# A change to a kernel

A Trainium2 kernel in raw Bass. Each change is traced through the code before it is run; then its result is given, and at the end why.

## The inputs

From the reference program:

~~~python
kernel_name = 'mk_adaln_ffn_d1_seqx_r4_f74301'
_drawn_inputs = setup_inputs
def setup_inputs(seed: int=0):
    np.random.seed(seed)
    _w = jnp.asarray
    def _rec_inputs():
        import jax
        import jax.numpy as jnp
        _rk = jax.random.key(seed)
        x = -1.394e-06 + 0.9999 * jax.random.normal(jax.random.fold_in(_rk, 1), (16, 256, 512), jnp.float32)
        _lenS = 256 - jax.random.randint(jax.random.fold_in(_rk, 7), (16,), 0, max(1, 256 // 4) + 1, jnp.int32)
        _lenS2 = 256 - jax.random.randint(jax.random.fold_in(_rk, 8), (16,), 0, max(1, 256 // 4) + 1, jnp.int32)
        cond_2048 = -0.00499425 + 1.0058 * jax.random.normal(jax.random.fold_in(_rk, 11), (16, 512), jnp.float32)
        return (x, cond_2048)
    x, cond_2048 = _rec_inputs()
    def _L0_cond_setup():
        import jax, jax.numpy as jnp
        import numpy as np
        B, T, D = (16, 128, 512)
        key = jax.random.key(seed)
        k0, k1, k2, k3 = jax.random.split(key, 4)
        scale = 1.0 / np.sqrt(D)
        return {'initial_state': jax.random.normal(k0, (B, D), jnp.float32), 'inputs': jax.random.normal(k1, (B, T, D), jnp.float32), 'W_ih': jax.random.normal(k2, (D, 3 * D), jnp.float32) * scale, 'W_hh': jax.random.normal(k3, (D, 3 * D), jnp.float32) * scale, 'b_ih': jnp.zeros((3 * D,), jnp.float32), 'b_hh': jnp.zeros((3 * D,), jnp.float32)}
    _L0_cond_all = _L0_cond_setup()
    _L0_cond_in = {k: v for k, v in _L0_cond_all.items() if k in ('W_ih', 'W_hh', 'b_ih', 'b_hh')}
    del _L0_cond_all
    def _L0_ffn_setup():
        import jax, jax.numpy as jnp
        import numpy as np
        IN_F, OUT_F = (512, 512)
        N_EXPERTS, RANK, TOP_K = (8, 128, 2)
        key = jax.random.key(seed)
        k_x, k_r, k_a, k_b = jax.random.split(key, 4)
        hidden_states = jax.random.normal(k_x, (4, 1024, IN_F), dtype=jnp.float32)
        router_w = jax.random.normal(k_r, (IN_F, N_EXPERTS), dtype=jnp.float32) * IN_F ** (-0.5)
        Wa = jax.random.normal(k_a, (N_EXPERTS, IN_F, RANK), dtype=jnp.float32) * IN_F ** (-0.5)
        Wb = jax.random.normal(k_b, (N_EXPERTS, RANK, OUT_F), dtype=jnp.float32) * RANK ** (-0.5)
        return {'hidden_states': hidden_states, 'router_w': router_w, 'Wa': Wa, 'Wb': Wb}
    _L0_ffn_all = _L0_ffn_setup()
    _L0_ffn_in = {k: v for k, v in _L0_ffn_all.items() if k in ('router_w', 'Wa', 'Wb')}
    del _L0_ffn_all
    return {'x': x, 'cond_2048': cond_2048, 'L0_cond_W_ih': _L0_cond_in['W_ih'], 'L0_cond_W_hh': _L0_cond_in['W_hh'], 'L0_cond_b_ih': _L0_cond_in['b_ih'], 'L0_cond_b_hh': _L0_cond_in['b_hh'], 'L0_ffn_router_w': _L0_ffn_in['router_w'], 'L0_ffn_Wa': _L0_ffn_in['Wa'], 'L0_ffn_Wb': _L0_ffn_in['Wb']}
def setup_inputs(seed=0):
    import zlib
    import numpy as np
    out = dict(_drawn_inputs(seed))
    spreads = {'L0_cond_b_ih': (0.0, 0.1), 'L0_cond_b_hh': (0.0, 0.1)}
    factors = {}
    for name, (base, spread) in spreads.items():
        noise = np.random.default_rng([zlib.crc32(name.encode()), seed]).standard_normal(out[name].shape)
        drawn = base * np.exp(spread * noise) if base else spread * noise
        out[name] = jnp.asarray(drawn.astype(out[name].dtype))
    for name, factor in factors.items():
        out[name] = (out[name] * factor).astype(out[name].dtype)
    return out
~~~

## The kernel

This version passes the check below. Parts that the changes do not touch are left out, as marked.

~~~python
from contextlib import ExitStack
import concourse.bass as bass
from concourse import mybir
F32 = mybir.dt.float32
F16 = mybir.dt.float16
U32 = mybir.dt.uint32
ALU = mybir.AluOpType
ACT = mybir.ActivationFunctionType
P = 128
PART_SCALE = 128.0
PROD_SCALE = PART_SCALE * PART_SCALE
TERMS = ((0, 0), (0, 1), (1, 0))
NORM_FLOOR = 1e-12
HN, RG, ZG = 0, 1, 2
def wait(eng, sem, value):
    if value > 0:
        eng.wait_ge(sem, value)
def gru_moe_kernel(nc, x, cond, W_ih, W_hh, b_ih, b_hh, router_w, Wa, Wb, out):
    B, T, D = x.shape
    NE, _, R = Wa.shape
    K = D // P
    S = P // B
    NB = T // S
    DOWN, UP, ADD = S + 4, S + 5, S + 5
    AHEAD = 3
    FIRST = 3
# ... lines 27 to 29 left out
    with ExitStack() as ctx:
        def sb(name, shape, dt=F32):
            return ctx.enter_context(nc.sbuf_tensor(name, shape, dt))
        def ps(name, shape):
            return ctx.enter_context(nc.psum_tensor(name, shape, F32))
        def sem(name):
            return ctx.enter_context(nc.semaphore(name))
# ... lines 37 to 46 left out
        win = sb("win", [P, 2, K, K, P], F16)
        wa = sb("wa", [P, 2, K, NE, R], F16)
        wb = sb("wb", [P, 2, NE, D], F16)
        rw = sb("rw", [P, 2, K, NE], F16)
        bias_h = sb("bias_h", [P, 3, P])
        bias_i = sb("bias_i", [P, 3, P])
        bias_s = sb("bias_s", [P, 3, P])
        bias_hi = sb("bias_hi", [P, 3, P], F16)
        bias_own = sb("bias_own", [P, 3, P], F16)
        bias_row = sb("bias_row", [P, 3, P], F16)
        scale_rows = sb("scale_rows", [P, K, 32], F16)
        low_row = sb("low_row", [P, 1])
        step_rows = sb("step_rows", [P, 2])
        bias_n = sb("bias_n", [P, 32])
        bias_n_turned = sb("bias_n_turned", [P, 32])
        bias_n_scaled = sb("bias_n_scaled", [P, K])
        ones = sb("ones", [P, 1])
# ... lines 64 to 68 left out
        XIN, XS = 5, 3
# ... lines 70 to 76 left out
        HB = 3
        st = sb("st", [P, K, 32], F16)
        hparts = sb("hparts", [P, HB, K, S, 32], F16)
# ... lines 80 to 105 left out
        y32 = sb("y32", [P, P])
# ... lines 107 to 109 left out
        gates = [ps(f"gates{i}", [P, 4 * P]) for i in range(2)]
        zbank = ps("zbank", [P, 4 * P])
        pairs = [ps(f"pairs{i}", [P, 4 * P]) for i in range(2)]
        nbank = ps("nbank", [P, 4 * P])
        ybank = ps("ybank", [P, 4 * P])
        obank = ps("obank", [P, 4 * P])
        LAST = T - DOWN
        last_y, last_o = [ybank, zbank], [obank] + pairs + gates
        first_banks = [obank, ybank, obank]
        def n_at(b, m):
            return (nbank, obank, zbank, nbank)[m] if b == 0 else nbank
        def y_at(m):
            return ybank if m < LAST else last_y[(m - LAST) % 2]
        def o_at(m):
            return obank if m < LAST else last_o[(m - LAST) % len(last_o)]
        consts_ready = sem("consts_ready")
        cond_loaded = sem("cond_loaded")
        bias_loaded = sem("bias_loaded")
        bias_step = sem("bias_step")
        whh_loaded = [sem(f"whh{k}_loaded") for k in range(K)]
        wih_loaded = [sem(f"wih{k}_loaded") for k in range(K)]
        wa_loaded, wb_loaded, rw_loaded = sem("wa_loaded"), sem("wb_loaded"), sem("rw_loaded")
        hi_split = sem("hi_split")
        win_hi_split = sem("win_hi_split")
        win_scaled = sem("win_scaled")
        win_split = sem("win_split")
# ... lines 136 to 147 left out
        seeded = sem("seeded")
        gi_done = sem("gi_done")
        gi_ready = sem("gi_ready")
        z_seeded = sem("z_seeded")
# ... lines 152 to 174 left out
        wt_ready = sem("wt_ready")
        comb_step = sem("comb_step")
        y_done = sem("y_done")
        yhi_ready = sem("yhi_ready")
        y32_ready = sem("y32_ready")
        ylo_ready = sem("ylo_ready")
        o_done = sem("o_done")
        acc_done = sem("acc_done")
        out_sent = sem("out_sent")
        N_CONST = 22
        SQ_STEPS, TOP_STEPS, RN_STEPS, COMB_STEPS = 2, 2, 2, 4
        SPLITS = []
        def split_ih(k):
            for g in range(2):
                src = wih32[:, k, g, :].rearrange("p (j c) -> p j c", j=K)
                parts = [wx[:, p, k, :, g * P:(g + 1) * P] for p in range(2)]
                SPLITS.append((wih_loaded[k], 16, src, parts[0], [(src, parts[0], parts[1])]))
# ... lines 192 to 196 left out
        def win_parts(k):
            rows = wih32[:, k, 2, :].rearrange("p (j m c) -> p j m c", m=K, c=32)
            return rows, [win[:, p, k, :, :].rearrange("p m (j c) -> p j m c", c=32) for p in range(2)]
        for k in range(K):
            split_ih(k)
        N_IH_SPLITS = len(SPLITS)
        for k in range(K):
            split_hh(k)
        N_GRU_SPLITS = len(SPLITS)
        def split_wb(e):
            src = wb32[:, e, :]
            SPLITS.append((wb_loaded, 16, src, wb[:, 0, e, :], [(src, wb[:, 0, e, :], wb[:, 1, e, :])]))
# ... lines 209 to 214 left out
        LATE = 2
        SPLITS.append((rw_loaded, 16 * K, rw32[:, :, :], rw[:, 0, :, :],
                       [(rw32[:, :, :], rw[:, 0, :, :], rw[:, 1, :, :])]))
        N_RW_SPLITS = len(SPLITS)
# ... lines 219 to 224 left out
                wa_split_at[NE // 2] = len(SPLITS)
            for e in range(half * NE // 2, (half + 1) * NE // 2):
                split_wb(e)
                wb_split_at[e] = len(SPLITS)
        def splits_before(n):
            return sum(len(SPLITS[i][4]) for i in range(n))
        X_AT = 6
        def past(n):
            return n // S % HB
        block = ctx.enter_context(nc.Block())
        @block.sync
        def _(sp):
            def load_x(b):
                wait(sp, acc_done, (b - XIN) * NE + 1)
                loaded = first_loaded[b] if b < FIRST else xin_loaded[b % 2]
                sp.dma_start(xin[:, b % XIN, :], x_blocks[b]).then_inc(loaded, 16)
            def turn_x(b):
                sp.wait_ge(xlo_ready, b + 1)
                wait(sp, pair_done, S // 2 * (b - XS + 1))
                wait(sp, gi_done, K * (b - XS + 1))
                for part in range(2):
                    sp.dma_start_transpose(xs[:, b % XS, part, :, :], xh[:, b % 2, part, :]).then_inc(x_turned[b % 2], 16)
            def store(f):
                sp.wait_ge(acc_done, (f + 1) * NE)
                sp.dma_start(out_blocks[f], outb[:, :]).then_inc(out_sent, 16)
            def load_hh(k):
                for j in range(K):
                    d0 = j * P + k * 32
                    sp.dma_start(whh32[32 * j:32 * j + 32, k, :, :, :].rearrange("p g j c -> p (g j c)"),
                                 W_hh[d0:d0 + 32, :]).then_inc(whh_loaded[k], 16)
            def load_wa(k):
                for j in range(K):
                    d0 = j * P + k * 32
                    sp.dma_start(wa32[k][32 * j:32 * j + 32, :, :],
                                 Wa[:, d0:d0 + 32, :].rearrange("e p r -> p e r")).then_inc(wa_loaded, 16)
            load_x(0)
            sp.wait_ge(consts_ready, 2)
            for j in range(K):
                sp.dma_start(cond_sb[32 * j:32 * j + B, :], cond[:, j * P:(j + 1) * P]).then_inc(cond_loaded, 16)
                for tile, vector in ((bias_h, b_hh), (bias_i, b_ih)):
                    sp.dma_start(tile[32 * j:32 * j + 2, :, :],
                                 vector.rearrange("(o g j c) -> j o g c", o=1, g=3, j=K)[j].broadcast_to([2, 3, P])
                                 ).then_inc(bias_loaded, 16)
                n0 = 2 * D + j * P
                sp.dma_start(bias_n[32 * j:32 * j + K, :], b_ih[n0:n0 + P].rearrange("(m c) -> m c", c=32)
                             ).then_inc(bias_loaded, 16)
            load_x(1)
            for k in range(K):
                load_hh(k)
            load_x(2)
            for k in range(K):
                sp.dma_start(rw32[:, k, :], router_w.rearrange("(j k c) e -> k j c e", j=K, k=K)[k]
                             ).then_inc(rw_loaded, 16)
            sp.wait_ge(weights_split, splits_before(N_IH_SPLITS))
            sp.wait_ge(win_split, K)
            sp.dma_start(wb32, Wb.rearrange("e r n -> r e n")).then_inc(wb_loaded, 16)
            load_wa(0)
            load_wa(1)
            load_x(3)
            sp.wait_ge(weights_split, splits_before(N_GRU_SPLITS))
            load_wa(2)
            load_wa(3)
            for i in range(NB + 2):
                if i >= 2:
                    store(i - 2)
                if i + 4 < NB:
                    load_x(i + 4)
                if i + 3 < NB:
                    turn_x(i + 3)
            sp.wait_ge(out_sent, 16 * NB)
        @block.gpsimd
        def _(pool):
# ... lines 297 to 327 left out
            def split_x(b, half, n):
                of = slice(half * D // 2, (half + 1) * D // 2)
                pool.wait_ge(xhi_ready, b + 1)
                pool.wait_ge(x_scaled, b - 2)
                pool.wait_ge(both_parts_ready, 2 * (n + 2))
                low = nc.gpsimd.tensor_tensor(xh[:, b % 2, 1, of], x128[:, of], xh[:, b % 2, 0, of], ALU.subtract)
                if half:
                    low.then_inc(xlo_ready, 1)
            def fold_squares(f, n):
                pool.wait_ge(sq_ready, f + 1)
                if n < T:
                    pool.wait_ge(both_parts_ready, 2 * (n + 2))
                nc.gpsimd.tensor_tensor(sq2[:, :], sq[:, 0:2 * P], sq[:, 2 * P:4 * P], ALU.add).then_inc(sq_step, 1)
            def add_squares(f, n):
                pool.wait_ge(sq_step, f * SQ_STEPS + 1)
                wait(pool, logits_done, f)
                if n < T:
                    pool.wait_ge(both_parts_ready, 2 * (n + 2))
                nc.gpsimd.tensor_tensor(sqs[:, :], sq2[:, 0:P], sq2[:, P:2 * P], ALU.add).then_inc(sq_step, 1)
            def low_y(m):
                pool.wait_ge(yhi_ready, m + 1)
                pool.wait_ge(y32_ready, m + 1)
                wait(pool, o_done, m - 1)
                nc.gpsimd.tensor_tensor(y[:, m % 2, 1, :], y32[:, :], y[:, m % 2, 0, :], ALU.subtract
                                        ).then_inc(ylo_ready, 1)
            def invert_norm(f):
                r0, most = f * RN_STEPS, NORM_FLOOR * PROD_SCALE
                pool.wait_ge(router_read, f + 1)
                nc.gpsimd.tensor_scalar(normf[:, :], router[:, NE:NE + 1], PROD_SCALE, most * most, ALU.mult, ALU.max
                                        ).then_inc(rnorm_step, 1)
                pool.wait_ge(rnorm_step, r0 + 1)
                wait(pool, wt_ready, f)
                nc.gpsimd.tensor_tensor(rnorm[:, :], normf[:, :], root_pow[:, :], ALU.pow).then_inc(rnorm_step, 1)
            def gaps(f):
                pool.wait_ge(top_step, f * TOP_STEPS + 1)
                wait(pool, wt_ready, f)
                nc.gpsimd.tensor_tensor(gap[:, 0:1], top[:, 0:1], top[:, 1:2], ALU.subtract).then_inc(gap_ready, 1)
                nc.gpsimd.tensor_tensor(gap[:, 1:2], top[:, 1:2], top[:, 0:1], ALU.subtract).then_inc(gap_ready, 1)
                pool.wait_ge(top_step, (f + 1) * TOP_STEPS)
                nc.gpsimd.tensor_copy(top_no[:, :], top_at[:, :]).then_inc(gap_ready, 1)
            def combine(f):
                c0 = f * COMB_STEPS
                pool.wait_ge(wt_ready, f + 1)
                nc.gpsimd.tensor_scalar(wts[:, :], wt[:, :], 1 / PROD_SCALE, None, ALU.mult).then_inc(comb_step, 1)
                pool.wait_ge(comb_step, c0 + 1)
                pool.wait_ge(gap_ready, 3 * (f + 1))
                for t in range(2):
                    nc.gpsimd.tensor_scalar(pick[:, t, :], expert_no[:, :], top_no[:, t:t + 1], wts[:, t:t + 1],
                                            ALU.is_equal, ALU.mult).then_inc(comb_step, 1)
                pool.wait_ge(comb_step, c0 + 3)
                wait(pool, acc_done, f * NE)
                nc.gpsimd.tensor_tensor(comb[:, :], pick[:, 0, :], pick[:, 1, :], ALU.add).then_inc(comb_step, 1)
            for k in range(K):
                split_win(k)
            def beside(n):
                i, s = n // S, n % S
                if s == 1 and 1 <= i:
                    fold_squares(i - 1, n)
                if s == 2 and 1 <= i:
                    add_squares(i - 1, n)
                if s == X_AT + 1 and i + 3 < NB:
                    split_x(i + 3, 0, n)
                if s == 0 and 1 <= i and i + 2 < NB:
                    split_x(i + 2, 1, n)
                if 0 <= n - DOWN:
                    low_y(n - DOWN)
                if s == 3 and 1 <= i:
                    invert_norm(i - 1)
                    gaps(i - 1)
                if s == 4 and 1 <= i:
                    combine(i - 1)
            def last_experts():
                fold_squares(NB - 1, T)
                add_squares(NB - 1, T)
                for m in range(LAST, T):
                    low_y(m)
                    if m == LAST + 3:
                        invert_norm(NB - 1)
                        gaps(NB - 1)
                    if m == LAST + 4:
                        combine(NB - 1)
            for n in range(T):
                beside(n)
            last_experts()
        @block.scalar
        def _(act):
            for k in range(K):
                act.dma_start(wih32[:, k, :, :].rearrange("p g n -> p (g n)"), W_ih[k * P:(k + 1) * P, :]
                              ).then_inc(wih_loaded[k], 16)
            def split_win(k):
                rows, (hi, _) = win_parts(k)
                act.wait_ge(wih_loaded[k], 16)
                nc.scalar.activation(hi, rows, ACT.Copy, scale=PART_SCALE).then_inc(win_hi_split, 1)
                wait(act, win_split, k)
                nc.scalar.activation(x128[:, :], wih32[:, k, 2, :], ACT.Copy, scale=PART_SCALE).then_inc(win_scaled, 1)
            def split_weights(n):
                loaded, count, src, hi, _ = SPLITS[n]
                act.wait_ge(loaded, count)
                nc.scalar.activation(hi, src, ACT.Copy, scale=PART_SCALE).then_inc(hi_split, 1)
            def split_first(b):
                act.wait_ge(first_turned, b + 1)
                nc.scalar.activation(xs[:, b, 0, :, :].rearrange("p k t -> p (k t)"), first_banks[b][:, :], ACT.Copy,
                                     scale=PART_SCALE).then_inc(xhi_ready, 1)
            def split_x(b):
                act.wait_ge(xin_loaded[b % 2], 16 * ((b - FIRST) // 2 + 1))
                wait(act, x_turned[b % 2], 32 * ((b - FIRST) // 2))
                nc.scalar.activation(xh[:, b % 2, 0, :], xin[:, b % XIN, :], ACT.Copy, scale=PART_SCALE
                                     ).then_inc(xhi_ready, 1)
            def scale_x(b):
                wait(act, xlo_ready, b)
                act.wait_ge(win_split, K)
                nc.scalar.activation(x128[:, :], xin[:, b % XIN, :], ACT.Copy, scale=PART_SCALE).then_inc(x_scaled, 1)
            def seed(n):
                q = n % 2
                act.wait_ge(pair_done, n // 2 + 1)
                wait(act, rh_turned, n - 1)
                nc.scalar.activation(gates[n % 2][:, 0:2 * P], pairs[n // 2 % 2][:, 0:2 * P], ACT.Copy,
                                     scale=step_rows[:, q:q + 1]).then_inc(seeded, 1)
            def seed_z(n):
                q = n % 2
                act.wait_ge(pair_done, n // 2 + 1)
                wait(act, z_turned, n)
                nc.scalar.activation(zbank[:, 0:P], pairs[n // 2 % 2][:, 2 * P:3 * P], ACT.Copy,
                                     scale=step_rows[:, q:q + 1]).then_inc(z_seeded, 1)
            def add_gi_bias(b, m):
                act.wait_ge(gi_done, K * b + m + 1)
                if b >= 2 and m == 1:
                    act.wait_ge(logits_done, b - 1)
                nc.scalar.activation(gi_n[:, b % 2, m, :], n_at(b, m)[:, 0:P], ACT.Identity,
                                     bias=bias_n_scaled[:, m:m + 1]).then_inc(gi_ready, 1)
            def copy_high(n):
                act.wait_ge(hhi_ready, n + 2)
                nc.scalar.activation(hparts[:, past(n), :, n % S, 0:B], st[:, :, 0:B], ACT.Copy
                                     ).then_inc(both_parts_ready, 1)
            def gru_step(n):
                act.wait_ge(rh_summed, n + 1)
                nc.scalar.activation(rr[:, :], pre[:, RG, :, :].rearrange("p k b -> p (k b)"), ACT.Sigmoid,
                                     scale=1 / PROD_SCALE).then_inc(r_ready, 1)
                act.wait_ge(z_summed, n + 1)
                zpre = pre[:, ZG, :, :].rearrange("p k b -> p (k b)")
                nc.scalar.activation(zz[:, :, :].rearrange("p k b -> p (k b)"), zpre, ACT.Sigmoid,
                                     scale=1 / PROD_SCALE).then_inc(z_ready, 1)
                nc.scalar.activation(omz[:, :], zpre, ACT.Sigmoid, scale=-1 / PROD_SCALE)
                act.wait_ge(npre_ready, n + 1)
                nc.scalar.activation(nn[:, :], npre[:, :, :].rearrange("p k b -> p (k b)"), ACT.Tanh,
                                     scale=1 / PROD_SCALE).then_inc(n_ready, 1)
                if n + 1 < T:
                    seed_z(n + 1)
            def square(f):
                wait(act, sq_step, (f - 1) * SQ_STEPS + 1)
                act.wait_ge(h_ready, (f + 1) * S + 1)
                nc.scalar.activation(sq[:, :], hist[:, f % HB, :, :, :].rearrange("p k s b -> p (k s b)"), ACT.Square
                                     ).then_inc(sq_ready, 1)
            def gather_states(f, part):
                act.wait_ge(both_parts_ready, 2 * ((f + 1) * S + 1))
                wait(act, logits_done, f)
                nc.scalar.activation(hf[:, part, :, :].rearrange("p k (s b) -> p (k s) b", b=B),
                                     hparts[:, f % HB, :, :, part * B:(part + 1) * B].rearrange(
                                         "p k s b -> p (k s) b"), ACT.Copy).then_inc(hf_ready, 1)
            def read_router(f):
                act.wait_ge(logits_done, f + 1)
                wait(act, top_step, f * TOP_STEPS)
                wait(act, rnorm_step, f * RN_STEPS)
                nc.scalar.activation(router[:, :], nbank[:, P:P + NE + 1], ACT.Copy).then_inc(router_read, 1)
            def weigh(f):
                act.wait_ge(rnorm_step, (f + 1) * RN_STEPS)
                act.wait_ge(gap_ready, 3 * f + 2)
                wait(act, comb_step, f * COMB_STEPS)
                nc.scalar.activation(wt[:, :], gap[:, :], ACT.Sigmoid, scale=rnorm[:, :]).then_inc(wt_ready, 1)
            def split_y(m):
                act.wait_ge(y_done, m + 1)
                wait(act, o_done, m - 1)
                nc.scalar.activation(y[:, m % 2, 0, :], y_at(m)[:, 0:P], ACT.Copy, scale=1 / PART_SCALE
                                     ).then_inc(yhi_ready, 1)
                wait(act, ylo_ready, m)
                nc.scalar.activation(y32[:, :], y_at(m)[:, 0:P], ACT.Copy, scale=1 / PART_SCALE).then_inc(y32_ready, 1)
            def beside(n):
                i, s = n // S, n % S
                if s == 3 and 1 <= i <= NB:
                    read_router(i - 1)
                if 0 <= n - DOWN < T:
                    split_y(n - DOWN)
                if n + 2 < T:
                    seed(n + 2)
                if s == 0 and 1 <= i <= NB:
                    square(i - 1)
                if s in (1, 2) and 1 <= i <= NB:
                    gather_states(i - 1, s - 1)
                if s == 4 and 1 <= i <= NB:
                    weigh(i - 1)
                if s % 2 and i + 1 < NB:
                    add_gi_bias(i + 1, s // 2)
                if s == X_AT and i + 3 < NB:
                    split_x(i + 3)
                    scale_x(i + 3)
                if n == 0:
                    split_first(2)
                if 0 <= n - LATE < len(SPLITS) - N_GRU_SPLITS:
                    split_weights(N_GRU_SPLITS + n - LATE)
            def last_experts():
                square(NB - 1)
                for m in range(LAST, T):
                    split_y(m)
                    if m in (LAST, LAST + 1):
                        gather_states(NB - 1, m - LAST)
                    if m == LAST + 2:
                        read_router(NB - 1)
                    if m == LAST + 4:
                        weigh(NB - 1)
            act.wait_ge(consts_ready, 4)
            nc.scalar.activation(table_use[:, :], ones[:, :], ACT.Sigmoid)
            split_first(0)
# ... lines 540 to 543 left out
            for n in range(N_IH_SPLITS, N_GRU_SPLITS):
                split_weights(n)
                if n == N_IH_SPLITS + 2:
                    split_first(1)
                if n == N_IH_SPLITS + 3:
                    act.wait_ge(bias_step, 2)
                    add_gi_bias(0, 0)
                    add_gi_bias(0, 1)
                    add_gi_bias(0, 2)
            add_gi_bias(0, 3)
            copy_high(-1)
            act.wait_ge(consts_ready, N_CONST)
            act.wait_ge(primed, 2)
            seed(0)
            act.wait_ge(gi_ready, K - 1)
            seed_z(0)
# ... lines 560 to 566 left out
        def _(dve):
            def split_first(b):
                hi, lo = [xs[:, b, part, :, :].rearrange("p k t -> p (k t)") for part in range(2)]
                dve.wait_ge(xhi_ready, b + 1)
                nc.vector.scalar_tensor_tensor(out=lo, in0=first_banks[b][:, :], scalar=PART_SCALE, in1=hi,
                                               op0=ALU.mult, op1=ALU.subtract).then_inc(xlo_ready, 1)
            def split_weights(n):
                dve.wait_ge(hi_split, n + 1)
                for src, hi, lo in SPLITS[n][4]:
                    nc.vector.scalar_tensor_tensor(out=lo, in0=src, scalar=PART_SCALE, in1=hi, op0=ALU.mult,
                                                   op1=ALU.subtract).then_inc(weights_split, 1)
# ... lines 578 to 598 left out
            def high_low(n):
                dve.wait_ge(h_ready, n + 2)
                nc.vector.tensor_tensor(hparts[:, past(n), :, n % S, B:2 * B], hist[:, past(n), :, n % S, :],
                                        st[:, :, 0:B], ALU.subtract).then_inc(both_parts_ready, 1)
# ... lines 603 to 613 left out
            def gru_step(n):
# ... lines 615 to 628 left out
                nc.vector.tensor_tensor(rhn[:, :, :].rearrange("p k b -> p (k b)"), rr[:, :],
                                        pre[:, HN, :, :].rearrange("p k b -> p (k b)"), ALU.mult).then_inc(rhn_ready, 1)
                if n % S == 0:
                    dve.wait_ge(gi_ready, K * (n // S + 1))
# ... lines 633 to 638 left out
                nc.vector.scalar_tensor_tensor(out=u[:, :], in0=nn[:, :], scalar=PART_SCALE, in1=omz[:, :],
                                               op0=ALU.mult, op1=ALU.mult).then_inc(u_ready, 1)
                dve.wait_ge(u_ready, n + 1)
                uu = u[:, :].rearrange("p (k b) -> p k b", b=B)
                nc.vector.tensor_tensor(st[:, :, 0:B], uu, v[:, :, :], ALU.add).then_inc(hhi_ready, 1)
                nc.vector.tensor_tensor(hist[:, past(n), :, n % S, :], uu, v[:, :, :], ALU.add).then_inc(h_ready, 1)
                high_low(n)
            def rank_experts(f):
                dve.wait_ge(router_read, f + 1)
                wait(dve, gap_ready, 3 * f)
                nc.vector.max(top[:, :], router[:, 0:NE]).then_inc(top_step, 1)
                dve.wait_ge(top_step, f * TOP_STEPS + 1)
                nc.vector.max_index(top_at[:, :], top[:, :], router[:, 0:NE]).then_inc(top_step, 1)
            def add_expert(m):
                f, e = m // NE, m % NE
                dve.wait_ge(o_done, m + 1)
                if e == 0:
                    dve.wait_ge(comb_step, (f + 1) * COMB_STEPS)
                if e == NE - 1:
                    wait(dve, out_sent, 16 * f)
                wait(dve, acc_done, m)
                nc.vector.scalar_tensor_tensor(out=(outb if e == NE - 1 else acc)[:, :], in0=o_at(m)[:, :],
                                               scalar=comb[:, e:e + 1],
                                               in1=(xin[:, f % XIN, :] if e == 0 else acc[:, :]),
                                               op0=ALU.mult, op1=ALU.add).then_inc(acc_done, 1)
            def beside(n):
                i, s = n // S, n % S
                if 0 <= n - ADD < T:
                    add_expert(n - ADD)
                if s == 3 and 1 <= i <= NB:
                    rank_experts(i - 1)
                if n == 0:
                    split_first(2)
                if 0 <= n - 1 - LATE < len(SPLITS) - N_GRU_SPLITS:
                    split_weights(N_GRU_SPLITS + n - 1 - LATE)
            def last_experts():
                for m in range(LAST, T):
                    add_expert(m - 1)
                    if m == LAST + 3:
                        rank_experts(NB - 1)
                add_expert(T - 1)
            split_first(0)
            for n in range(N_GRU_SPLITS):
                if n == N_IH_SPLITS:
# ... lines 683 to 692 left out
        def _(pe):
            def turned(b, k, part):
                return xs[:, b % XS, part, k, :]
            def turn_first(b):
                pe.wait_ge(first_loaded[b], 16)
                if b == 2:
                    pe.wait_ge(gi_ready, K)
                for k in range(K):
                    mm = nc.tensor.transpose(first_banks[b][:, k * P:(k + 1) * P], xin[:, b, k * P:(k + 1) * P],
                                             ident[:, :])
                mm.then_inc(first_turned, 1)
            def wait_turned(b):
                if b < FIRST:
                    pe.wait_ge(xlo_ready, b + 1)
                else:
                    pe.wait_ge(x_turned[b % 2], 32 * ((b - FIRST) // 2 + 1))
            def pair_part(p, half):
                bank, b, t0 = pairs[p % 2], 2 * p // S, 2 * p % S * B
                if half == 0:
                    wait(pe, seeded, 2 * (p - 1))
                    wait(pe, z_seeded, 2 * (p - 1))
                    for j in range(K):
                        nc.tensor.matmul(bank[32 * j:32 * j + 32, 0:3 * P], scale_rows[:, j, :],
                                         bias_row[:, :, :].rearrange("p g c -> p (g c)"), start=True, stop=False,
                                         skip_group_check=True)
                    wait_turned(b)
                for k in (2 * half, 2 * half + 1):
                    for ph, pw in TERMS:
                        for j in range(K):
                            mm = nc.tensor.matmul(bank[32 * j:32 * j + 32, P:3 * P], turned(b, k, ph)[:, t0:t0 + 2 * B],
                                                  wx[:, pw, k, j, :], start=False, stop=(k == K - 1),
                                                  skip_group_check=True)
                if half:
                    mm.then_inc(pair_done, 1)
            def n_part(b, m, half):
                for i in range(6 * half, 6 * half + 6):
                    k, (ph, pw) = i // len(TERMS), TERMS[i % len(TERMS)]
                    if i == 0:
                        wait_turned(b)
                        if b or m == K - 1:
                            pe.wait_ge(gi_ready, K * b + m if b else 1)
                    if b >= 2 and m == 2 and i == 0:
                        pe.wait_ge(router_read, b - 1)
                    for j in range(K):
                        own = slice(32 * j, 32 * j + 32)
                        mm = nc.tensor.matmul(n_at(b, m)[own, 0:P], win[:, pw, k, m, own], turned(b, k, ph),
                                              start=(i == 0), stop=(i == 11), skip_group_check=True)
                if half:
                    mm.then_inc(gi_done, 1)
            def state_part(n):
                g = gates[n % 2]
                prior = hparts[:, past(n - 1), :, (n - 1) % S, :]
                pe.wait_ge(seeded, n + 1)
                pe.wait_ge(hhi_ready, n + 1)
                for k in range(K):
                    if n == 0:
                        pe.wait_ge(weights_split, splits_before(N_IH_SPLITS + 3 * (k + 1)))
                    for j in range(K):
                        nc.tensor.matmul(g[32 * j:32 * j + 32, 0:2 * P], st[:, k, :], whh[:, 1, k, j, 0:2 * P],
                                         start=False, stop=False, skip_group_check=True)
                pe.wait_ge(both_parts_ready, 2 * (n + 1))
                for k in range(K):
                    for j in range(K):
                        mm = nc.tensor.matmul(g[32 * j:32 * j + 32, 0:2 * P], prior[:, k, :], whh[:, 0, k, j, 0:2 * P],
                                              start=False, stop=(k == K - 1), skip_group_check=True)
                mm.then_inc(rh_done, 1)
                pe.wait_ge(z_seeded, n + 1)
                for k in range(K):
                    for j in range(K):
                        nc.tensor.matmul(zbank[32 * j:32 * j + 32, 0:P], st[:, k, :], whh[:, 1, k, j, 2 * P:3 * P],
                                         start=False, stop=False, skip_group_check=True)
                for k in range(K):
                    for j in range(K):
                        mm = nc.tensor.matmul(zbank[32 * j:32 * j + 32, 0:P], prior[:, k, :],
                                              whh[:, 0, k, j, 2 * P:3 * P], start=False, stop=(k == K - 1),
                                              skip_group_check=True)
                mm.then_inc(z_done, 1)
            def route(f):
                if f == 0:
                    pe.wait_ge(weights_split, splits_before(N_RW_SPLITS))
                if f == NB - 2:
                    pe.wait_ge(gi_ready, K * NB)
                wait(pe, router_read, f)
                pe.wait_ge(sq_step, (f + 1) * SQ_STEPS)
                nc.tensor.matmul(nbank[:, P + NE:P + NE + 1], sqs[:, :], ones[:, :], start=True, stop=True,
                                 skip_group_check=True)
                pe.wait_ge(hf_ready, 2 * (f + 1))
                n = 0
                for k in range(K):
                    for ph, pw in TERMS:
                        mm = nc.tensor.matmul(nbank[:, P:P + NE], hf[:, ph, k, :], rw[:, pw, k, :], start=(n == 0),
                                              stop=(n == 3 * K - 1), skip_group_check=True)
                        n += 1
                mm.then_inc(logits_done, 1)
            def expert_down(m):
                f, e = m // NE, m % NE
                wait(pe, yhi_ready, m if m <= LAST else m - 1)
                wait(pe, y32_ready, m if m <= LAST else m - 1)
                if m == LAST + 1:
                    pe.wait_ge(z_turned, T)
                if e == 0:
                    pe.wait_ge(both_parts_ready, 2 * ((f + 1) * S + 1))
                if m in wa_split_at:
                    pe.wait_ge(weights_split, splits_before(wa_split_at[m]))
                n = 0
                for k in range(K):
                    for ph, pw in TERMS:
                        for j in range(K):
                            own = slice(32 * j, 32 * j + 32)
                            mm = nc.tensor.matmul(y_at(m)[own, 0:P], wa[:, pw, k, e, own],
                                                  hparts[:, f % HB, k, :, ph * B:(ph + 1) * B],
                                                  start=(n == 0), stop=(n == 3 * K - 1), skip_group_check=True)
                        n += 1
                mm.then_inc(y_done, 1)
            def expert_up(m):
                pe.wait_ge(ylo_ready, m + 1)
                if m <= LAST:
                    wait(pe, acc_done, m)
                elif m < LAST + len(last_o):
                    pe.wait_ge(seeded, T)
                    pe.wait_ge(z_turned, T)
                    pe.wait_ge(rh_turned, T)
                else:
                    pe.wait_ge(acc_done, m - len(last_o) + 1)
                if m in wb_split_at:
                    pe.wait_ge(weights_split, splits_before(wb_split_at[m]))
                for n, (ph, pw) in enumerate(TERMS):
                    for j in range(K):
                        own = slice(32 * j, 32 * j + 32)
                        mm = nc.tensor.matmul(o_at(m)[own, :], y[:, m % 2, ph, own], wb[:, pw, m % NE, :],
                                              start=(n == 0), stop=(n == 2), skip_group_check=True)
                mm.then_inc(o_done, 1)
            def beside(n):
                i, s = n // S, n % S
                if 0 <= n - DOWN < T:
                    expert_down(n - DOWN)
                if i + 1 < NB:
                    n_part(i + 1, s // 2, s % 2)
                if 0 <= n - UP < T:
                    expert_up(n - UP)
                if n + AHEAD < T:
                    pair_part((n + AHEAD) // 2, (n + 1) % 2)
                if s == 3 and 1 <= i <= NB:
                    route(i - 1)
                if n == 0:
                    turn_first(2)
            def last_experts():
                expert_down(LAST)
                expert_down(LAST + 1)
                for m in range(LAST - 1, T):
                    expert_up(m)
                    if m + 3 < T:
                        expert_down(m + 3)
                    if m == LAST + 1:
                        route(NB - 1)
            pe.wait_ge(consts_ready, N_CONST)
            zeros = st[:, :, :].rearrange("p k c -> p (k c)")
            for g in gates:
                for c in range(2):
                    mm = nc.tensor.matmul(g[:, c * P:(c + 1) * P], zeros, zeros, start=(c == 0), stop=(c == 1),
                                          skip_group_check=True)
                mm.then_inc(primed, 1)
            pe.wait_ge(ident_step, 2)
            turn_first(0)
            turn_first(1)
            pe.wait_ge(win_split, K)
            for m in range(K):
                n_part(0, m, 0)
                n_part(0, m, 1)
            pe.wait_ge(bias_step, 7)
            pe.wait_ge(weights_split, splits_before(N_IH_SPLITS))
            pair_part(0, 0)
            pair_part(0, 1)
            pair_part(1, 0)
            for n in range(T):
                state_part(n)
                beside(n)
            last_experts()
_INS = ['x', 'cond_2048', 'L0_cond_W_ih', 'L0_cond_W_hh', 'L0_cond_b_ih', 'L0_cond_b_hh', 'L0_ffn_router_w',
        'L0_ffn_Wa', 'L0_ffn_Wb']
def kernel(**inputs):
# ... lines 874 to 878 left out
    for name in _INS:
        a = np.ascontiguousarray(inputs[name])
        arrays[f"in_{name}"] = a
        args.append(nc.dram_tensor(f"in_{name}", a.shape, mybir.dt.from_np(a.dtype), kind="ExternalInput").ap())
    shape = inputs['x'].shape
    args.append(nc.dram_tensor("out_0", shape, F32, kind="ExternalOutput").ap())
# ... lines 885 to 887 left out
~~~

## The check

Each version is built for the chip and then run in the instruction-level simulator with its race detector on. The run must end, and the outputs must be finite and agree with the reference within bounds. A version can fail by a data race, a semaphore race, a deadlock, NaN or inf, wrong values, a read of memory that it has not written, or a refusal by the build. The simulator fills memory that was never written with NaN and refuses most reads of bytes that still belong to an earlier tile.

## Change 1, to the kernel above

~~~diff
--- before.py
+++ after.py
@@ -54,6 +54,7 @@
         bias_hi = sb("bias_hi", [P, 3, P], F16)
         bias_own = sb("bias_own", [P, 3, P], F16)
         bias_row = sb("bias_row", [P, 3, P], F16)
+        bias_sums = sb("bias_sums", [P, 2 * P])
         scale_rows = sb("scale_rows", [P, K, 32], F16)
         low_row = sb("low_row", [P, 1])
         step_rows = sb("step_rows", [P, 2])
@@ -114,7 +115,7 @@
         ybank = ps("ybank", [P, 4 * P])
         obank = ps("obank", [P, 4 * P])
         LAST = T - DOWN
-        last_y, last_o = [ybank, zbank], [obank] + pairs + gates
+        last_y, last_o = [zbank, ybank], [obank] + pairs + gates
         first_banks = [obank, ybank, obank]
         def n_at(b, m):
             return (nbank, obank, zbank, nbank)[m] if b == 0 else nbank
@@ -126,6 +127,9 @@
         cond_loaded = sem("cond_loaded")
         bias_loaded = sem("bias_loaded")
         bias_step = sem("bias_step")
+        bias_done = sem("bias_done")
+        bias_kept = sem("bias_kept")
+        bias_put = sem("bias_put")
         whh_loaded = [sem(f"whh{k}_loaded") for k in range(K)]
         wih_loaded = [sem(f"wih{k}_loaded") for k in range(K)]
         wa_loaded, wb_loaded, rw_loaded = sem("wa_loaded"), sem("wb_loaded"), sem("rw_loaded")
@@ -178,6 +182,7 @@
         yhi_ready = sem("yhi_ready")
         y32_ready = sem("y32_ready")
         ylo_ready = sem("ylo_ready")
+        last_ylo_ready = sem("last_ylo_ready")
         o_done = sem("o_done")
         acc_done = sem("acc_done")
         out_sent = sem("out_sent")
@@ -228,7 +233,7 @@
                 wb_split_at[e] = len(SPLITS)
         def splits_before(n):
             return sum(len(SPLITS[i][4]) for i in range(n))
-        X_AT = 6
+        X_AT = 5
         def past(n):
             return n // S % HB
         block = ctx.enter_context(nc.Block())
@@ -385,10 +390,8 @@
                     fold_squares(i - 1, n)
                 if s == 2 and 1 <= i:
                     add_squares(i - 1, n)
-                if s == X_AT + 1 and i + 3 < NB:
-                    split_x(i + 3, 0, n)
-                if s == 0 and 1 <= i and i + 2 < NB:
-                    split_x(i + 2, 1, n)
+                if s in (0, 4) and 1 <= i and i + 2 < NB:
+                    split_x(i + 2, s // 4, n)
                 if 0 <= n - DOWN:
                     low_y(n - DOWN)
                 if s == 3 and 1 <= i:
@@ -396,19 +399,13 @@
                     gaps(i - 1)
                 if s == 4 and 1 <= i:
                     combine(i - 1)
-            def last_experts():
-                fold_squares(NB - 1, T)
-                add_squares(NB - 1, T)
-                for m in range(LAST, T):
-                    low_y(m)
-                    if m == LAST + 3:
-                        invert_norm(NB - 1)
-                        gaps(NB - 1)
-                    if m == LAST + 4:
-                        combine(NB - 1)
             for n in range(T):
                 beside(n)
-            last_experts()
+            fold_squares(NB - 1, T)
+            add_squares(NB - 1, T)
+            invert_norm(NB - 1)
+            gaps(NB - 1)
+            combine(NB - 1)
         @block.scalar
         def _(act):
             for k in range(K):
@@ -449,6 +446,12 @@
                 wait(act, z_turned, n)
                 nc.scalar.activation(zbank[:, 0:P], pairs[n // 2 % 2][:, 2 * P:3 * P], ACT.Copy,
                                      scale=step_rows[:, q:q + 1]).then_inc(z_seeded, 1)
+            def keep_biases():
+                act.wait_ge(bias_done, 1)
+                nc.scalar.activation(bias_sums[:, :], pairs[1][:, P:3 * P], ACT.Copy).then_inc(bias_kept, 1)
+            def put_biases(p):
+                act.wait_ge(z_seeded, 2 * (p - 1))
+                nc.scalar.activation(pairs[p % 2][:, P:3 * P], bias_sums[:, :], ACT.Copy).then_inc(bias_put, 1)
             def add_gi_bias(b, m):
                 act.wait_ge(gi_done, K * b + m + 1)
                 if b >= 2 and m == 1:
@@ -499,26 +502,31 @@
                 wait(act, o_done, m - 1)
                 nc.scalar.activation(y[:, m % 2, 0, :], y_at(m)[:, 0:P], ACT.Copy, scale=1 / PART_SCALE
                                      ).then_inc(yhi_ready, 1)
-                wait(act, ylo_ready, m)
-                nc.scalar.activation(y32[:, :], y_at(m)[:, 0:P], ACT.Copy, scale=1 / PART_SCALE).then_inc(y32_ready, 1)
+                if m < LAST:
+                    wait(act, ylo_ready, m)
+                    nc.scalar.activation(y32[:, :], y_at(m)[:, 0:P], ACT.Copy, scale=1 / PART_SCALE
+                                         ).then_inc(y32_ready, 1)
             def beside(n):
                 i, s = n // S, n % S
-                if s == 3 and 1 <= i <= NB:
+                if s == 3 and 1 <= i:
                     read_router(i - 1)
-                if 0 <= n - DOWN < T:
+                if 0 <= n - DOWN:
                     split_y(n - DOWN)
                 if n + 2 < T:
                     seed(n + 2)
-                if s == 0 and 1 <= i <= NB:
-                    square(i - 1)
-                if s in (1, 2) and 1 <= i <= NB:
-                    gather_states(i - 1, s - 1)
-                if s == 4 and 1 <= i <= NB:
-                    weigh(i - 1)
+                if s % 2 == 0 and n + 4 < T:
+                    put_biases(n // 2 + 2)
                 if s % 2 and i + 1 < NB:
                     add_gi_bias(i + 1, s // 2)
+                if s == 0 and 1 <= i:
+                    square(i - 1)
+                if s in (1, 2) and 1 <= i:
+                    gather_states(i - 1, s - 1)
+                if s == 4 and 1 <= i:
+                    weigh(i - 1)
                 if s == X_AT and i + 3 < NB:
                     split_x(i + 3)
+                if s == X_AT + 2 and i + 3 < NB:
                     scale_x(i + 3)
                 if n == 0:
                     split_first(2)
@@ -530,7 +538,7 @@
                     split_y(m)
                     if m in (LAST, LAST + 1):
                         gather_states(NB - 1, m - LAST)
-                    if m == LAST + 2:
+                    if m == LAST + 3:
                         read_router(NB - 1)
                     if m == LAST + 4:
                         weigh(NB - 1)
@@ -550,6 +558,7 @@
                     add_gi_bias(0, 0)
                     add_gi_bias(0, 1)
                     add_gi_bias(0, 2)
+                    keep_biases()
             add_gi_bias(0, 3)
             copy_high(-1)
             act.wait_ge(consts_ready, N_CONST)
@@ -649,6 +658,11 @@
                 nc.vector.max(top[:, :], router[:, 0:NE]).then_inc(top_step, 1)
                 dve.wait_ge(top_step, f * TOP_STEPS + 1)
                 nc.vector.max_index(top_at[:, :], top[:, :], router[:, 0:NE]).then_inc(top_step, 1)
+            def split_y(m):
+                dve.wait_ge(yhi_ready, m + 1)
+                nc.vector.scalar_tensor_tensor(out=y[:, m % 2, 1, :], in0=y_at(m)[:, 0:P], scalar=1 / PART_SCALE,
+                                               in1=y[:, m % 2, 0, :], op0=ALU.mult, op1=ALU.subtract
+                                               ).then_inc(last_ylo_ready, 1)
             def add_expert(m):
                 f, e = m // NE, m % NE
                 dve.wait_ge(o_done, m + 1)
@@ -673,6 +687,7 @@
                     split_weights(N_GRU_SPLITS + n - 1 - LATE)
             def last_experts():
                 for m in range(LAST, T):
+                    split_y(m)
                     add_expert(m - 1)
                     if m == LAST + 3:
                         rank_experts(NB - 1)
@@ -709,12 +724,9 @@
             def pair_part(p, half):
                 bank, b, t0 = pairs[p % 2], 2 * p // S, 2 * p % S * B
                 if half == 0:
-                    wait(pe, seeded, 2 * (p - 1))
-                    wait(pe, z_seeded, 2 * (p - 1))
-                    for j in range(K):
-                        nc.tensor.matmul(bank[32 * j:32 * j + 32, 0:3 * P], scale_rows[:, j, :],
-                                         bias_row[:, :, :].rearrange("p g c -> p (g c)"), start=True, stop=False,
-                                         skip_group_check=True)
+                    if p == 1:
+                        pe.wait_ge(bias_kept, 1)
+                    wait(pe, bias_put, p - 1)
                     wait_turned(b)
                 for k in (2 * half, 2 * half + 1):
                     for ph, pw in TERMS:
@@ -724,6 +736,14 @@
                                                   skip_group_check=True)
                 if half:
                     mm.then_inc(pair_done, 1)
+            def put_first_biases():
+                pe.wait_ge(bias_step, 7)
+                for bank in pairs:
+                    for j in range(K):
+                        mm = nc.tensor.matmul(bank[32 * j:32 * j + 32, 0:3 * P], scale_rows[:, j, :],
+                                              bias_row[:, :, :].rearrange("p g c -> p (g c)"), start=True, stop=True,
+                                              skip_group_check=True)
+                mm.then_inc(bias_done, 1)
             def n_part(b, m, half):
                 for i in range(6 * half, 6 * half + 6):
                     k, (ph, pw) = i // len(TERMS), TERMS[i % len(TERMS)]
@@ -733,10 +753,8 @@
                             pe.wait_ge(gi_ready, K * b + m if b else 1)
                     if b >= 2 and m == 2 and i == 0:
                         pe.wait_ge(router_read, b - 1)
-                    for j in range(K):
-                        own = slice(32 * j, 32 * j + 32)
-                        mm = nc.tensor.matmul(n_at(b, m)[own, 0:P], win[:, pw, k, m, own], turned(b, k, ph),
-                                              start=(i == 0), stop=(i == 11), skip_group_check=True)
+                    mm = nc.tensor.matmul(n_at(b, m)[:, 0:P], win[:, pw, k, m, :], turned(b, k, ph),
+                                          start=(i == 0), stop=(i == 11), skip_group_check=True)
                 if half:
                     mm.then_inc(gi_done, 1)
             def state_part(n):
@@ -786,10 +804,13 @@
                 mm.then_inc(logits_done, 1)
             def expert_down(m):
                 f, e = m // NE, m % NE
-                wait(pe, yhi_ready, m if m <= LAST else m - 1)
-                wait(pe, y32_ready, m if m <= LAST else m - 1)
-                if m == LAST + 1:
+                if m == LAST:
                     pe.wait_ge(z_turned, T)
+                elif m <= LAST + 1:
+                    wait(pe, yhi_ready, min(m, LAST))
+                    wait(pe, y32_ready, min(m, LAST))
+                else:
+                    pe.wait_ge(last_ylo_ready, m - 1 - LAST)
                 if e == 0:
                     pe.wait_ge(both_parts_ready, 2 * ((f + 1) * S + 1))
                 if m in wa_split_at:
@@ -797,15 +818,16 @@
                 n = 0
                 for k in range(K):
                     for ph, pw in TERMS:
-                        for j in range(K):
-                            own = slice(32 * j, 32 * j + 32)
-                            mm = nc.tensor.matmul(y_at(m)[own, 0:P], wa[:, pw, k, e, own],
-                                                  hparts[:, f % HB, k, :, ph * B:(ph + 1) * B],
-                                                  start=(n == 0), stop=(n == 3 * K - 1), skip_group_check=True)
+                        mm = nc.tensor.matmul(y_at(m)[:, 0:P], wa[:, pw, k, e, :],
+                                              hparts[:, f % HB, k, :, ph * B:(ph + 1) * B],
+                                              start=(n == 0), stop=(n == 3 * K - 1))
                         n += 1
                 mm.then_inc(y_done, 1)
             def expert_up(m):
-                pe.wait_ge(ylo_ready, m + 1)
+                if m < LAST:
+                    pe.wait_ge(ylo_ready, m + 1)
+                else:
+                    pe.wait_ge(last_ylo_ready, m + 1 - LAST)
                 if m <= LAST:
                     wait(pe, acc_done, m)
                 elif m < LAST + len(last_o):
@@ -817,10 +839,8 @@
                 if m in wb_split_at:
                     pe.wait_ge(weights_split, splits_before(wb_split_at[m]))
                 for n, (ph, pw) in enumerate(TERMS):
-                    for j in range(K):
-                        own = slice(32 * j, 32 * j + 32)
-                        mm = nc.tensor.matmul(o_at(m)[own, :], y[:, m % 2, ph, own], wb[:, pw, m % NE, :],
-                                              start=(n == 0), stop=(n == 2), skip_group_check=True)
+                    mm = nc.tensor.matmul(o_at(m)[:, :], y[:, m % 2, ph, :], wb[:, pw, m % NE, :],
+                                          start=(n == 0), stop=(n == 2))
                 mm.then_inc(o_done, 1)
             def beside(n):
                 i, s = n // S, n % S
@@ -828,12 +848,12 @@
                     expert_down(n - DOWN)
                 if i + 1 < NB:
                     n_part(i + 1, s // 2, s % 2)
+                if s == 3 and 1 <= i:
+                    route(i - 1)
                 if 0 <= n - UP < T:
                     expert_up(n - UP)
                 if n + AHEAD < T:
                     pair_part((n + AHEAD) // 2, (n + 1) % 2)
-                if s == 3 and 1 <= i <= NB:
-                    route(i - 1)
                 if n == 0:
                     turn_first(2)
             def last_experts():
@@ -857,9 +877,10 @@
             turn_first(1)
             pe.wait_ge(win_split, K)
             for m in range(K):
+                if m == K - 1:
+                    put_first_biases()
                 n_part(0, m, 0)
                 n_part(0, m, 1)
-            pe.wait_ge(bias_step, 7)
             pe.wait_ge(weights_split, splits_before(N_IH_SPLITS))
             pair_part(0, 0)
             pair_part(0, 1)
~~~

### Trace

1. The hunks in order, with B=16, T=256, K=4, S=8, NB=32, NE=8, DOWN=12, UP=ADD=13, LAST=244.
- `bias_sums` [P, 256] fp32 is added, 1 KiB per partition.
- `last_y` becomes `[zbank, ybank]`.
- Semaphores `bias_done`, `bias_kept`, `bias_put` and `last_ylo_ready` are added.
- `X_AT` goes 6 to 5. Pool's `split_x` moves to s=0 and s=4; ACT's `scale_x` moves to s=7.
- Pool's tail loses `low_y`; its other calls are kept.
- ACT gains `keep_biases` and `put_biases`, and drops `y32` for m >= 244. The order in `beside` shifts, and the tail `read_router` moves to LAST+3.
- DVE gains `split_y` in the tail.
- PE: `pair_part` drops its bias matmuls and seed waits; `put_first_biases` is added. `n_part`, `expert_down` and `expert_up` merge four column tiles into one. Waits change, and `route` precedes `expert_up`.

2. Are the first biases in place? `put_first_biases` writes columns 0:384 of both `pairs` banks with `start=True`, in all four quadrants. The bits of those columns are set afterwards, so `pair_part(0)` with `start=False` adds. For p=1, `pe.wait_ge(bias_kept, 1)` holds PE until ACT has read `pairs[1]`. ACT itself waits `bias_done` 1, placed on the last matmul. PE meanwhile works on `pairs[0]` only, so the banks do not meet.

3. Does an ACT-written bias survive for p >= 2? The Trainium skill's PSUM page says that ScalarE writes neither set nor clear written-bits, and that a matmul without first_mm adds where the bit is set. No matmul clears `pairs` bits until the tail, so they stay set and the add takes place. Columns 0:128 are never added to, so the HN bias remains. The output is fp32, legal for ACT into PSUM, and `bias_sums` was written by `keep_biases` before any read.

4. Is `put_biases` ordered against readers? At n=0, p=2, it waits `z_seeded` 2, raised by `seed_z(1)`. The old content of `pairs[0]` is read by seed(0), seed(1), seed_z(0) and seed_z(1). ACT is strict FIFO, and the wait covers the last of them. At n=100, p=52, the wait is 102, met by seed_z(101); the readers are steps 100 and 101. The last call is n=250, p=127, wait 252. PE's half 0 of p=52 falls at n=101 and waits `bias_put` 51, the 51st call. The last, p=127 at n=251, waits 126. Those counts agree, and the removed `seeded` wait follows transitively.

5. Can `put_biases` block itself? It needs ACT's `gru_step(n)` ahead of `beside(n)`. The ACT main loop is left out, so that order is not shown. PE's half 1 of pair (n+2)/2, needed by seed(n+2) just before, falls in PE `beside(n)` for even n and needs only earlier puts. No printed cycle exists.

6. Does waiting `bias_step` 7 before `n_part(0, 3)` hang? ACT sits in `keep_biases` at split N_IH_SPLITS+3 until it is met. If steps 3 to 7 needed later ACT splits, this would stick. `prepare_bias` and its call site are left out. The printed ACT part already waits `bias_step` 2 at the same place, and no printed later ACT line feeds the bias.

7. The x pipeline, b=3: ACT writes the high part at n=5 and `x128` at n=7; Pool subtracts halves at n=8 and n=12. `xlo_ready` reaches 4, the transpose follows, and `n_part(3, 0, 0)` is at n=16. In general the second half is at 8(b-2)+4, the use at 8(b-1). Next `scale_x(4)` at n=15 waits `xlo_ready` 4, after both halves. `x_scaled` counts b-2, agreeing. Reuse of `xh` for b=5 at n=21 waits `x_turned[1]` 32, the turn of b=3. The last, b=31, runs ACT at i=28 and Pool at i=29; both guards admit it.

8. `route` before `expert_up`, n=8i+3: it needs `hf_ready` 2i, from ACT `beside(8i+2)`, and Pool's add there. Pool's prior `low_y(8i-11)` waits `o_done` 8i-12, already past. ACT's `split_y(8i-10)` waits `o_done` 8i-11, from up(8i-12) at n=8i+1. No cycle. For `nbank`, ACT's m=1 read waits `logits_done` b-1, and `n_part` m=2 waits `router_read` b-1, so route's writes never meet those reads.

9. Merged matmuls: `win[..., m, :]` has 128 columns, giving 128 output partitions, the same as four `own` slices. `wa` likewise. `expert_up` writes 512 fp32, one bank. Dropping `skip_group_check` leaves ordinary start-to-stop groups; earlier groups on these banks end with `stop`.

10. Tail banks. down(244) writes `zbank` after `z_turned` 256. down(245) writes `ybank` after `yhi_ready` 244 and `y32_ready` 244, both given for m=243. down(246) waits `last_ylo_ready` 1, and DVE's `split_y(244)` had waited `yhi_ready` 245, so both `zbank` reads are over. down(255) waits 10, through m=253. ACT and DVE never read one y bank together: DVE waits ACT's read, and ACT no longer does the second read. DVE has one PSUM input, and its fp16 output is in SBUF. The `y` slot reuse is covered by ACT's `o_done` m-1 wait.

11. Tail deadlock question. DVE `split_y(244)` precedes add(243); it needs `o_done` 243 through ACT, given by up(242) at n=255. PE then runs up(243), then down(246). up(244) waits `acc_done` 244. down(248) waits 3: split_y(246) follows add(244), whose up(244) is done. `route(31)` follows. ACT's read_router at m=247 needs only route, as y_done 248 and o_done 246 are earlier. DVE ranks at m=247 after add(246), and up(246) follows route without an acc wait. Pool's gaps and ACT's weigh at 248 follow. `combine(31)` waits `acc_done` 248 from add(247), before add(248) asks `comb_step` 128. ACT's weigh precedes its split_y(249), so DVE's split_y(249) is served. up(249) reuses `obank` after `acc_done` 245.

12. Forecast: no fault follows from printed lines. The riskiest access is ACT's bias write into `pairs`, closed by `act.wait_ge(z_seeded, 2 * (p - 1))` and PE's `wait(pe, bias_put, p - 1)`. The residual risks are the unseen bias preparation and the ACT loop order. A pass is expected.

Verdict before the run: it passes the check (chance of passing: 86 in 100).

### Result

The version passed the check. It also gave the right result on a Trainium2 chip.

## Why change 1 passed

A near version failed with a semaphore race:

~~~text
SemaphoreRace: DVE (I-15394) increments semaphore 170:ylo_ready from 244 to 245 and is not ordered after PE (I-46323)'s wait for it >= 244, which can be met by Pool (I-2463) (incremented it to 244) and also by this update: on hardware the wait may pass after either.
~~~

From that version to this one:

~~~diff
--- before.py
+++ after.py
@@ -183,4 +183,5 @@
         y32_ready = sem("y32_ready")
         ylo_ready = sem("ylo_ready")
+        last_ylo_ready = sem("last_ylo_ready")
         o_done = sem("o_done")
         acc_done = sem("acc_done")
@@ -662,5 +663,5 @@
                 nc.vector.scalar_tensor_tensor(out=y[:, m % 2, 1, :], in0=y_at(m)[:, 0:P], scalar=1 / PART_SCALE,
                                                in1=y[:, m % 2, 0, :], op0=ALU.mult, op1=ALU.subtract
-                                               ).then_inc(ylo_ready, 1)
+                                               ).then_inc(last_ylo_ready, 1)
             def add_expert(m):
                 f, e = m // NE, m % NE
@@ -810,5 +811,5 @@
                     wait(pe, y32_ready, min(m, LAST))
                 else:
-                    pe.wait_ge(ylo_ready, m - 1)
+                    pe.wait_ge(last_ylo_ready, m - 1 - LAST)
                 if e == 0:
                     pe.wait_ge(both_parts_ready, 2 * ((f + 1) * S + 1))
@@ -824,5 +825,8 @@
                 mm.then_inc(y_done, 1)
             def expert_up(m):
-                pe.wait_ge(ylo_ready, m + 1)
+                if m < LAST:
+                    pe.wait_ge(ylo_ready, m + 1)
+                else:
+                    pe.wait_ge(last_ylo_ready, m + 1 - LAST)
                 if m <= LAST:
                     wait(pe, acc_done, m)
~~~

The easiest place to break is the handover of the low half of `y` at m = 243 to 244. Pool's `low_y` now serves only m = 0 to 243 and raises `ylo_ready` to 244. From m = 244 DVE's `split_y` produces that half.

PE's tail issues `expert_down(LAST)` and `expert_down(LAST + 1)` before `expert_up(243)`, which waits `ylo_ready` 244. DVE's first increment needs only `yhi_ready` 245, which follows from that earlier `expert_down(244)`. Nothing orders it after PE's wait, nor after Pool's increment to 244.

In the near version it raised `ylo_ready`. The message says so: DVE takes it 244 to 245 while PE's wait for 244 "can be met by Pool (I-2463)" and also by DVE. With Pool at 243, DVE's increment could release `expert_up(243)` before `low_y(243)` had written its half (derived, not run).

Here `.then_inc(last_ylo_ready, 1)` gives DVE its own count. `expert_up` picks by `if m < LAST`, and `expert_down` waits `m - 1 - LAST`. The deciding rule behind the message: an increment that a `wait_ge` did not count, but that can also meet it, must be ordered after that wait or after the increments that the wait counted. The biases hold separately: `put_biases` waits for both steps' reads, and the written-bits stay set, as the Trainium skill's PSUM page states for ScalarE writes. The pass and the right chip result agree.

The trace in hindsight. The forecast was right. Steps 10 and 11 carried it for the tail: their counts recount correctly (1 for `expert_down(246)`, 3 for 248, 10 for 255). They never asked which engines raise `ylo_ready`, nor examined `expert_up(243)`'s wait for 244, so the split that the near run shows to matter went unargued. Steps 3 and 4 closed the bias risk soundly.

Step 2 is false in "PE meanwhile works on `pairs[0]` only": after `put_first_biases`, `n_part(0, 3)` writes `nbank` first. Its conclusion stands.

Step 5 rested on the left-out ACT loop order and step 6 on the left-out `prepare_bias`; the pass settles both doubts for the simulator.

To carry over. When a change moves the last iterations of a producer to another engine, list every engine that increments the old semaphore and check that each new increment is ordered after the earlier waits it could meet or after the increments those waits counted, or counts on its own semaphore.
